# A change to a kernel

A Trainium2 kernel in Tile. Each change is traced through the code before it is run; then its result is given, and at the end why.

## The inputs

The reference program's inputs, by name, type and shape:

~~~text
x: float32 [32, 512, 128]
adj: float32 [32, 512, 512]
L0_gnn_W: float32 [128, 128]
L0_gnn_b: float32 [128]
L1_gnn_W_in: float32 [128, 128]
L1_gnn_b_in: float32 [128]
L1_gnn_W_out: float32 [128, 128]
L1_gnn_b_out: float32 [128]
L1_gnn_W_node: float32 [128, 128]
L1_gnn_b_node: float32 [128]
L1_gnn_W_upd: float32 [128, 384]
L1_gnn_b_upd: float32 [128]
L2_gnn_ws0: float32 [128, 128]
L2_gnn_bs0: float32 [128]
L2_gnn_wd0: float32 [128, 128]
L2_gnn_bd0: float32 [128]
L2_gnn_wn0: float32 [128, 128]
L2_gnn_bn0: float32 [128]
L2_gnn_wu0: float32 [384, 128]
L2_gnn_bu0: float32 [128]
L2_gnn_ws1: float32 [128, 128]
L2_gnn_bs1: float32 [128]
L2_gnn_wd1: float32 [128, 128]
L2_gnn_bd1: float32 [128]
L2_gnn_wn1: float32 [128, 128]
L2_gnn_bn1: float32 [128]
L2_gnn_wu1: float32 [384, 128]
L2_gnn_bu1: float32 [128]
L2_gnn_ws2: float32 [256, 128]
L2_gnn_bs2: float32 [128]
L2_gnn_wd2: float32 [256, 128]
L2_gnn_bd2: float32 [128]
L2_gnn_wn2: float32 [256, 128]
L2_gnn_bn2: float32 [128]
L2_gnn_wu2: float32 [384, 128]
L2_gnn_bu2: float32 [128]
L2_gnn_ws3: float32 [384, 128]
L2_gnn_bs3: float32 [128]
L2_gnn_wd3: float32 [384, 128]
L2_gnn_bd3: float32 [128]
L2_gnn_wn3: float32 [384, 128]
L2_gnn_bn3: float32 [128]
L2_gnn_wu3: float32 [384, 128]
L2_gnn_bu3: float32 [128]
L3_gnn_W_msg: float32 [128, 128]
L3_gnn_b_msg: float32 [128]
L3_gnn_W_ih: float32 [384, 128]
L3_gnn_b_ih: float32 [384]
L3_gnn_W_hh: float32 [384, 128]
L3_gnn_b_hh: float32 [384]
~~~

## The kernel

This version passes the check below. Parts that the changes do not touch are left out, as marked.

~~~python
import heapq
from contextlib import ExitStack
import numpy as np
import concourse.bacc as bacc
import concourse.bass as bass
import concourse.tile as tile
from concourse import mybir
from concourse._compat import with_exitstack
from concourse.bass_utils import run_bass_kernel_spmd
from concourse.masks import make_identity
F32 = mybir.dt.float32
AF = mybir.ActivationFunctionType
ALU = mybir.AluOpType
AX = mybir.AxisListType
P = 128
B, N, D = 32, 512, 128
NC = N // P
# ... lines 18 to 34 stand in the diff
W_L1_UPD = W_L1_NODE + D
W_L2 = []
_at = W_L1_UPD + 3 * D
for _k in L2_CHUNKS:
    W_L2.append((_at, _at + _k * 2 * D))
    _at += _k * 3 * D
W_L3_MSG = _at
W_L3_IH = W_L3_MSG + D
W_L3_HH = W_L3_IH + 3 * D
W_COLS = W_L3_HH + 3 * D
RAW_L2 = []
_at = 0
for _k in L2_CHUNKS:
    RAW_L2.append((_at, _at + _k * 3 * D))
    _at += (_k + 1) * 3 * D
# ... lines 50 to 58 stand in the diff
        self.uses = []
        self.left = 0
        self.slot = self.old = self.tile = None
    def ap(self):
        if self.tile is None:
            pool = self.plan.psum if self.kind == "bank" else self.plan.sb
            self.tile = pool.tile(list(self.shape), F32, name=self.name, tag=f"{self.kind}_{self.slot}", bufs=1)
        return self.tile
class Op:
    __slots__ = ("engine", "us", "land", "emit", "after", "next", "waits", "bufs", "batch", "rank", "later", "tail", "ready", "key", "yields", "opens", "closes")
class Plan:
# ... lines 70 to 74 left out
        self.sb, self.psum, self.places, self.kept = sb, psum, places, kept
        self.ops, self.tags = [], {}
        self.batch = 0
    def buf(self, kind, shape=(P, N), name=None):
        if kind in self.places:
            return Buf(self, f"{name or kind}_{self.batch}", kind, shape)
        made = self.tags.setdefault(kind, [])
        b = Buf(self, f"{kind}_{self.batch}", kind, shape)
        ring = RING.get(kind, SMALL)
        b.slot, b.old = len(made) % ring, made[-ring] if len(made) >= ring else None
        made.append(b)
        return b
    def bank(self, name):
        return self.buf("bank", name=f"ps_{name}")
    def op(self, engine, us, emit, reads=(), writes=(), kb=0.0, rank=None, later=0.0, yields=False, behind=()):
        o = Op()
        o.engine, o.us, o.land, o.emit, o.batch, o.rank, o.later = engine, us, 0.0, emit, self.batch, rank, later
        o.yields, o.opens, o.closes = yields, 0, 0
        if kb:
            o.us = max(self.ISSUE, kb / self.RATE)
            o.land = self.TRANSFER + kb / self.ALONE - o.us
        o.after, o.next, o.bufs = dict.fromkeys(behind, True), [], []
        for group, written in ((reads, False), (writes, True)):
            for item in group:
                buf, part = item if isinstance(item, tuple) else (item, None)
                if written and buf.old is not None:
                    for other, _, _ in buf.old.uses:
                        o.after[other] = True
                for other, p, w in buf.uses:
                    if (w or written) and other is not o and (part is None or p is None or part & p):
                        o.after[other] = True
                buf.uses.append((o, part, written))
                if buf not in o.bufs:
                    o.bufs.append(buf)
        self.ops.append(o)
        return o
    def way(self, first, last):
        first.opens += 1
        last.closes += 1
# ... lines 114 to 136 left out
        def event(at, what, o=None):
# ... lines 138 to 194 left out
    WARM, COLD, RISE, SHORT = 0.2225, 0.428, 3.5, 0.7
    def kept_warm(self, done, product, begin):
        banks = {x for o in done for x in o.bufs if x.kind == "bank"}
        out, at, cold = [], begin, self.RISE
        for o in done:
            if o.engine == "PE":
# ... lines 201 to 208 left out
                at = o.ready + o.us
# ... lines 210 to 216 left out
def gnn_stack(
# ... lines 218 to 223 left out
    raw: bass.AP,
    bcol: bass.AP,
    brow: bass.AP,
    out: bass.AP,
):
    nc = tc.nc
    const = ctx.enter_context(tc.tile_pool(name="const", bufs=1))
# ... lines 231 to 237 stand in the diff
    rf_sb = const.tile([P, len(ROW_OF) * 2 * D], F32, name="rf_sb")
    b1_sb = const.tile([P, 2], F32, name="b1_sb")
    cf_sb = const.tile([P, len(L2_CHUNKS)], F32, name="cf_sb")
    t_sb = const.tile([P, T_COLS], F32, name="t_sb")
    cg_sb = const.tile([P, 4], F32, name="cg_sb")
    ident = const.tile([P, P], F32, name="ident")
    neg_half = const.tile([P, 2 * NC], F32, name="neg_half")
    def wt(col, n=D):
        return w_sb[:, col:col + n]
# ... lines 247 to 253 stand in the diff
        return 0.07 + n / 1920
    def t_act(n, pointers=0):
        return 0.09 + 0.093 * pointers + n / 1150
    def t_pool(n):
        return 0.15 + n / 450
    def t_pow(n):
        return 0.45 + 0.157 * n
    def op(*args, **kwargs):
        return plan.op(*args, **kwargs)
    def first(name):
        return FIRST.index(name) if name in FIRST else None
    def const_buf(name, ap):
        b = Buf(plan, name, name, None)
        b.tile, b.slot = ap, 0
        return b
    W1, W2F, W3, CS, RS, RF, CF, TS, ID, NH, CG, B1 = (const_buf(n, t) for n, t in (
        ("w1", w_sb), ("w2", w_sb), ("w3", w_sb), ("c_sb", c_sb), ("r_sb", r_sb), ("rf_sb", rf_sb),
        ("cf_sb", cf_sb), ("t_sb", t_sb), ("ident", ident), ("neg_half", neg_half), ("cg_sb", cg_sb), ("b1_sb", b1_sb)))
# ... lines 272 to 281 stand in the diff
        return W_L2[i][1] + n * D if k == 2 else W_L2[i][0] + (2 * n + k) * D
    def t15(k):
        return t_sb[:, FIFTEEN + k * D:FIFTEEN + (k + 1) * D]
    def setup():
# ... lines 286 to 294 stand in the diff
        op("SP", 0.5, lambda: nc.sync.dma_start(c_sb, bcol), [], [CS], kb=9, rank=first("c"))
# ... lines 296 to 305 stand in the diff
        raws = []
        for i in (0, 2, 3):
            lo, hi = RAW_L2[i][0], RAW_L2[i + 1][0] if i == 2 else RAW_COLS if i == 3 else RAW_L2[2][0]
            buf = plan.buf("s8", (P, NC, N), f"raw{i}")
            op("SP", 0.5, lambda buf=buf, lo=lo, hi=hi: nc.sync.dma_start(
                buf.ap().rearrange("p c n -> p (c n)")[:, :hi - lo], raw[:, lo:hi]), [], [buf], kb=(hi - lo) / 2, rank=first(f"raw{i}"))
            raws += [(buf, lo)] * (2 if i == 0 else 1)
        op("SP", 0.5, lambda: nc.sync.dma_start(w_sb[:, W_L3_MSG:], w[:, first_l2:]), [], [W3], kb=(W_COLS - W_L3_MSG) / 2)
        def block(i, col):
            buf, lo = raws[i]
            return buf.ap().rearrange("p c n -> p (c n)")[:, col - lo:col - lo + D]
        for i, (k, (proj, upd)) in enumerate(zip(L2_CHUNKS, RAW_L2, strict=True)):
            part = [0, 2] * k + [1] * k
            buf = raws[i][0]
            for lo in range(0, 3 * k, NC):
# ... lines 321 to 326 left out
                at = W_L2[i][0] + lo * D
# ... lines 328 to 331 left out
            for j in range(2):
# ... lines 333 to 336 left out
                mm(ps, lambda t, j=j: t[:, j * D:(j + 1) * D],
                   lambda c=c0 + j: c_sb[:, c:c + 1].to_broadcast([P, P]),
                   lambda i=i, c=upd + 2 * j * D: block(i, c), D, True, True, [buf, CS])
            mm(ps, lambda t: t[:, 2 * D:2 * D + 1], lambda i=i, c=upd + D: block(i, c),
               lambda c=c0 + 2: c_sb[:, c:c + 1], 1, True, True, [buf, CS])
            op("DVE", 0.08, lambda ps=ps, i=i, c=c0 + 3: nc.vector.tensor_add(
                cf_sb[:, i:i + 1], ps.ap()[:, 2 * D:2 * D + 1], c_sb[:, c:c + 1]), [ps, CS], [(CF, {i})])
            if i == 1:
                op("DVE", 0.08, lambda ps=ps: nc.vector.tensor_copy(b1_sb, ps.ap()[:, :2]), [ps], [B1])
# ... lines 346 to 353 stand in the diff
                return t_sb[:, at + k * D:at + (k + 1) * D]
            combine(0, lambda o, p=b12, q=b11: nc.vector.tensor_sub(o, wt(p), wt(q)), [wbuf])
# ... lines 356 to 362 stand in the diff
            def part(z):
                return (TS, {FIFTEEN + z}) if isinstance(z, int) else (W2F, {LAYER_OF[z[1]]})
            def emit():
                if how == "neg":
                    nc.vector.scalar_tensor_tensor(at(dst), at(x), -1.0, at(y), op0=ALU.mult, op1=ALU.subtract)
                else:
                    nc.vector.tensor_tensor(at(dst), at(x), at(y), op=ALU.add if how == "add" else ALU.subtract)
# ... lines 370 to 382 left out
        weigh((2, 1), (2, 1), (0, 1), "add")
        weigh((1, 2), (1, 2), (0, 2), "add")
        weigh((1, 2), (1, 2), (1, 1), "add")
    def program(b):
        plan.batch = b
        def buf(tag, shape=(P, N), name=None):
            return plan.buf(tag, shape, name)
# ... lines 390 to 395 stand in the diff
            xo = buf("s2", rows_shape, "xo")
            id_half = buf("s2", (P, NC, P), "id_half")
            for k, by in enumerate((0.5, -0.5)):
                op("DVE", t_ts(P), lambda k=k, by=by: nc.vector.tensor_scalar_mul(id_half.ap()[:, k, :], ident, by), [ID], [(id_half, {k})])
            ps = plan.bank("gate")
            mm(ps, lambda t: t, lambda: wt(W_L3_HH + 2 * D), lambda: h3T.ap(), N, True, True, [h3T, W3])
            op("ACT", t_act(N, 1), lambda ps=ps: nc.scalar.activation(hn.ap(), ps.ap(), AF.Identity, bias=cg_sb[:, 2:3], scale=0.5), [ps, CG], [hn])
            for k in range(2):
                s, part = slice(k * H, (k + 1) * H), {k}
# ... lines 405 to 409 left out
            for k in range(2):
                s, part = slice(k * H, (k + 1) * H), {k}
                ps_r, ps_n, ps_z, *ps_o = (plan.bank("gate") for _ in range(5))
                def gate(ps, lo, col, m, start, stop, mpart=None, s=s):
                    mm(ps, lambda t: t[:, lo:lo + H], lambda: wt(col), lambda: m.ap()[:, s], H, start, stop,
                       [(m, mpart) if mpart else m, W3], later=3.0 * k)
                def act(dst, src, fn, cg=None, reads=(), part=part, s=s, **kw):
                    bias = {} if cg is None else {"bias": cg_sb[:, cg:cg + 1]}
# ... lines 418 to 425 left out
                op("DVE", t_tt(H), lambda s=s: nc.vector.scalar_tensor_tensor(
                    u.ap()[:, s], rp.ap()[:, s], 1.0, hn.ap()[:, s], op0=ALU.add, op1=ALU.mult), [(rp, part), hn], [(u, part)])
                op("DVE", t_tt(H), lambda s=s, ps_n=ps_n: nc.vector.tensor_add(u.ap()[:, s], u.ap()[:, s], ps_n.ap()[:, :H]),
                   [(u, part), ps_n], [(u, part)])
                act(zp, lambda ps_z=ps_z: ps_z.ap()[:, :H], AF.Tanh, 1, [ps_z], scale=0.5)
                act(n, lambda s=s: u.ap()[:, s], AF.Tanh, 3, [(u, part)])
                op("DVE", t_tt(H), lambda s=s: nc.vector.scalar_tensor_tensor(
                    q.ap()[:, s], zp.ap()[:, s], 1.0, h3T.ap()[:, s], op0=ALU.add, op1=ALU.mult), [(zp, part), h3T], [(q, part)])
                op("DVE", t_tt(H), lambda s=s: nc.vector.scalar_tensor_tensor(
                    nw.ap()[:, s], zp.ap()[:, s], -1.0, n.ap()[:, s], op0=ALU.add, op1=ALU.mult), [(zp, part), (n, part)], [(nw, part)])
# ... lines 436 to 440 left out
                    op("DVE", t_tt(D), lambda c=2 * k + j, ps=ps_o[j]: nc.vector.tensor_add(
                        xo.ap()[:, c, :], x3.ap()[:, c, :], ps.ap()[:, :D]), [x3, ps_o[j]], [(xo, {2 * k + j})])
                op("SP", 0.4, lambda k=k: nc.sync.dma_start(out[b][:, 2 * k:2 * k + 2, :], xo.ap()[:, 2 * k:2 * k + 2, :]),
                   [(xo, {2 * k, 2 * k + 1})], [], kb=H / 2)
        xt, a, aT = buf("s2", rows_shape, "x"), buf("s8", (P, NC, N), "a"), buf("s8", (P, NC, N), "aT")
        sums = buf("sums", (P, 2 * NC))
        pieces = NC if b == 0 else 2
        def load(dst, src, kb, rank, behind=()):
# ... lines 449 to 464 left out
            op("DVE", 0.08, lambda: nc.vector.tensor_scalar_add(v8.ap()[:, 0:NC], mv.ap()[:, :, 1], LN_EPS), [mv], [(v8, {0})])
            return mv
        def normed_by_chunk(xin, out_tag):
            v8, inv, nb = buf("v8", (P, 2 * NC)), buf("sc", (P, 3 * NC)), buf("nb", (P, NC))
            mv = moments(xin, v8)
            op("POOL", t_pow(NC), lambda: nc.gpsimd.tensor_tensor(inv.ap()[:, :NC], v8.ap()[:, :NC], neg_half[:, :NC], op=ALU.pow),
               [(v8, {0}), NH], [(inv, {0})])
            h, stat = buf("s2", rows_shape, out_tag), sums
            for c in range(NC):
                at, mark = NC + c, 1 + c
                op("DVE", t_tt(N), lambda c=c: nc.vector.tensor_reduce(stat.ap()[:, c:c + 1], a.ap()[:, c, :], AX.X, ALU.add),
                   [(a, {c})], [(stat, {c})])
                op("DVE", 0.08, lambda c=c, at=at: nc.vector.tensor_scalar_add(v8.ap()[:, at:at + 1], stat.ap()[:, c:c + 1], 1.0),
                   [(stat, {c})], [(v8, {mark})])
                op("POOL", t_pow(1), lambda at=at: nc.gpsimd.tensor_tensor(
                    inv.ap()[:, at:at + 1], v8.ap()[:, at:at + 1], neg_half[:, :1], op=ALU.pow), [(v8, {mark}), NH], [(inv, {mark})])
                op("DVE", 0.08, lambda c=c: nc.vector.tensor_mul(
                    inv.ap()[:, 2 * NC + c:2 * NC + c + 1], inv.ap()[:, c:c + 1], inv.ap()[:, NC + c:NC + c + 1]),
                   [(inv, {0, mark})], [(inv, {mark + NC})])
                op("DVE", 0.08, lambda c=c: nc.vector.scalar_tensor_tensor(
                    nb.ap()[:, c:c + 1], mv.ap()[:, c, 0:1], -1.0, inv.ap()[:, 2 * NC + c:2 * NC + c + 1], op0=ALU.mult, op1=ALU.mult),
                   [mv, (inv, {mark + NC})], [(nb, {c})])
                op("ACT", t_act(D, 2), lambda c=c: nc.scalar.activation(
                    h.ap()[:, c, :], xin.ap()[:, c, :], AF.Relu, bias=nb.ap()[:, c:c + 1],
                    scale=inv.ap()[:, 2 * NC + c:2 * NC + c + 1]), [xin, (nb, {c}), (inv, {mark + NC})], [(h, {c})])
            return h, inv
        def normed(xin, out_tag, extra=None):
# ... lines 492 to 497 left out
            inv = buf("sc", (P, 3 * NC))
            op("POOL", t_pow(n), lambda: nc.gpsimd.tensor_tensor(inv.ap()[:, :n], v8.ap()[:, :n], neg_half[:, :n], op=ALU.pow),
               [v8, NH], [(inv, {0})])
            at = 0
            if extra:
                at = 2 * NC
                op("DVE", 0.08, lambda: nc.vector.tensor_mul(inv.ap()[:, at:at + NC], inv.ap()[:, 0:NC], inv.ap()[:, NC:2 * NC]),
                   [(inv, {0})], [(inv, {1})])
            nb = buf("nb", (P, NC))
            op("DVE", 0.08, lambda: nc.vector.scalar_tensor_tensor(nb.ap(), mv.ap()[:, :, 0], -1.0, inv.ap()[:, at:at + NC],
                                                                   op0=ALU.mult, op1=ALU.mult), [mv, inv], [nb])
            h = buf("s2", rows_shape, out_tag)
            for c in range(NC):
                op("ACT", t_act(D, 2), lambda c=c: nc.scalar.activation(
# ... lines 512 to 518 stand in the diff
                    "p c (b s) -> p c b s", b=NC) if len(m.shape) == 3 else m.ap().rearrange("p (c b s) -> p c b s", c=NC, b=NC)),
               [m], [blk])
            bounce = buf(f"turn_{name}", rows_shape)
            def away(k):
                if bounce.tile is None:
                    bounce.tile = dram.tile([P, NC, P], F32, name=bounce.name, tag=f"{bounce.kind}_{bounce.slot}", bufs=1)
                nc.sync.dma_start(bounce.tile[:, k, :].rearrange("(b s) n -> s b n", b=NC), blk.ap()[k * P // NC:(k + 1) * P // NC])
# ... lines 526 to 533 stand in the diff
        def transposed(h, name):
            if at_ends:
                ps, hT = plan.bank("t"), buf("s2", name=name)
                for c in range(NC):
                    op("PE", 0.109, lambda c=c: nc.tensor.transpose(ps.ap()[:, c * P:(c + 1) * P], h.ap()[:, c, :], ident),
                       [(h, {c}), ID], [(ps, {c})])
# ... lines 540 to 544 left out
        def aggregate(ps, feats, lo, m, start=True, stop=True):
            for c in range(NC):
                mm(ps, lambda t: t, lambda c=c: feats.ap()[:, c, lo:lo + D], lambda c=c: m.ap()[:, c, :], N,
                   start and c == 0, stop and c == NC - 1, [(feats, {c}), (m, {c})])
        def linear_t(ps, cols, rhs, wbuf, start=True, stop=True):
            for k, (col, r) in enumerate(zip(cols, rhs, strict=True)):
                mm(ps, lambda t: t, lambda col=col: wt(col), lambda r=r: r.ap(), N, start and k == 0,
                   stop and k == len(rhs) - 1, [r, wbuf])
        def linear_rows(ps, cols, lhs, wbuf):
            for c in range(NC):
                for k, (col, m) in enumerate(zip(cols, lhs, strict=True)):
                    mm(ps, lambda t, c=c: t[:, c * D:(c + 1) * D], lambda m=m, c=c: m.ap()[:, c * P:(c + 1) * P],
                       lambda col=col: wt(col), D, k == 0, k == len(lhs) - 1, [m, wbuf])
        def paired_rows(nodes, wcols, wbuf, bias, bbuf, col):
            sd = buf("s4", (P, NC, 2 * D), "sd")
            for h in range(NC // 2):
                ps = plan.bank("sd")
                for j in range(2):
                    c = 2 * h + j
                    for k, nk in enumerate(nodes):
                        mm(ps, lambda t, j=j: t[:, j * 2 * D:(j + 1) * 2 * D],
                           lambda nk=nk, c=c: nk.ap()[:, c * P:(c + 1) * P],
                           lambda k=k: wt(wcols + k * 2 * D, 2 * D), 2 * D, k == 0, k == len(nodes) - 1, [nk, wbuf])
                part = (sd, set(range(4 * h, 4 * h + 4)))
                op("DVE", t_tt(N), lambda ps=ps, h=h: nc.vector.tensor_add(
# ... lines 570 to 578 stand in the diff
            def half(m, k):
                return m.ap()[:, k * H:(k + 1) * H]
            def t(k):
                return t_sb[:, at + k * D:at + (k + 1) * D]
            def dve(o, a, b, reads, writes, sub=False, behind=()):
                op("DVE", t_tt(H), lambda: nc.vector.tensor_tensor(o(), a(), b(), op=ALU.subtract if sub else ALU.add), reads, writes, behind=behind)
# ... lines 585 to 596 left out
            def product(ps, k, lhs, rhs, reads, behind=()):
                for j in range(2):
                    op("PE", t_mm(D), lambda j=j: nc.tensor.matmul(
                        ps.ap()[:, k * H + j * D:k * H + (j + 1) * D], lhs()[:, j * P:(j + 1) * P], rhs(),
                        start=True, stop=True), reads, [ps], behind=behind)
# ... lines 602 to 608 left out
            op("DVE", t_tt(N), lambda: nc.vector.tensor_add(
                pair(dv)(), pair(ev)(), t_sb[:, None, None, at + 4 * D:at + 5 * D].to_broadcast([P, 2, 2, D])), [ev, (TS, {at + 4})], [dv])
# ... lines 611 to 619 left out
            op("DVE", t_tt(N), lambda: nc.vector.tensor_add(
                ev.ap(), bank_b.ap()[:, None, :H].to_broadcast([P, 2, H]), ev.ap()), [bank_b, ev], [ev])
# ... lines 622 to 626 left out
        def fifteen(f1, shares):
            H = N // 2
            if at_ends:
                pst, f1r = plan.bank("t"), buf("s2", rows_shape, "f1r")
                for c in range(NC):
                    op("PE", 0.109, lambda c=c: nc.tensor.transpose(pst.ap()[:, c * P:(c + 1) * P], f1.ap()[:, c * P:(c + 1) * P], ident),
                       [f1, ID], [(pst, {c})])
# ... lines 634 to 647 left out
            def half(m, i):
                return (lambda: m.ap()[:, i * H:(i + 1) * H]), (m, {i})
# ... lines 650 to 653 left out
            def bank_half(ps, i):
                return (lambda: ps.ap()[:, i * H:(i + 1) * H]), ps
            def dve(o, x, y, sub=False, n=H):
                op("DVE", t_tt(n), lambda: nc.vector.tensor_tensor(o[0](), x[0](), y[0](), op=ALU.subtract if sub else ALU.add), [x[1], y[1]], [o[1]])
            def kept(o, x):
                op("ACT", t_act(H), lambda: nc.scalar.copy(o[0](), x[0]()), [x[1]], [o[1]])
            def product(o, data, weight, wbuf, first):
                op("PE", t_mm(H), lambda: nc.tensor.matmul(o[0](), weight(), data[0](), start=first, stop=True, skip_group_check=True), [data[1], wbuf], [o[1]])
            def plain(k, o):
                return lambda: wt(third(k, o)), (W2F, {LAYER_OF[o]})
            def made(k):
                return lambda: t15(k), (TS, {FIFTEEN + k})
# ... lines 666 to 672 left out
            op("DVE", t_tt(N), lambda: nc.vector.tensor_add(
                col.ap().rearrange("p (k n) -> p k n", k=2), ge.ap()[:, :, :H], ge.ap()[:, :, H:]), [ge], [col])
# ... lines 675 to 677 left out
            A, Bc, C, E, Dc, F = (bank_half(banks[k], i) for k, i in ((0, 0), (1, 0), (2, 0), (2, 1), (3, 0), (3, 1)))
# ... lines 679 to 701 left out
            op("DVE", t_tt(H), lambda: nc.vector.scalar_tensor_tensor(
                result(0, 2)[0](), E[0](), -1.0, yv[0](), op0=ALU.mult, op1=ALU.subtract), [E[1], yv[1]], [result(0, 2)[1]])
# ... lines 704 to 711 left out
            dve(result(1, 0), bb, A, True)
            product(Bc, src(2, 1), *plain(2, 1), False)
            dve(result(1, 1), np8, Bc, True)
            product(F, src(2, 0), *made(5), False)
            dve(result(0, 1), v, F, True)
            for k in range(2):
# ... lines 718 to 725 stand in the diff
                op("ACT", 0.73, lambda c=c: nc.scalar.activation(
                    sq.ap(), a.ap()[:, c, :], AF.Copy, accum_out=sums.ap()[:, c:c + 1]), [(a, {c})], [sq, (sums, {c})])
            op("DVE", 0.08, lambda: nc.vector.tensor_scalar_add(v8.ap()[:, NC:], sums.ap()[:, :NC], 1.0), [(sums, set(range(NC)))], [(v8, {1})])
        hr, inv0 = normed_by_chunk(xt, "h") if b < 1 else normed(xt, "h", degree)
        diag = buf("s2", rows_shape, "diag")
# ... lines 731 to 749 stand in the diff
        linear_rows(ps0, [W_L0], [agg], (W1, {0}))
        z, y = buf("s2", name="z"), buf("s2", name="y")
        for c in range(NC):
            op("DVE", t_tt(D, 1), lambda c=c: nc.vector.scalar_tensor_tensor(
                z.ap()[:, c * D:(c + 1) * D], ps0.ap()[:, c * D:(c + 1) * D], inv0.ap()[:, NC + c:NC + c + 1],
                r_sb[:, R_L0:R_L0 + D], op0=ALU.mult, op1=ALU.add), [ps0, inv0, (RS, {0})], [(z, {c})])
        tt(y, lambda: nc.vector.scalar_tensor_tensor(y.ap(), z.ap(), 0.01, z.ap(), op0=ALU.mult, op1=ALU.max), N, [z])
        x1 = buf("s2", rows_shape, "xr")
        tt(x1, lambda: nc.vector.tensor_add(flat(x1), flat(xt), y.ap()), N, [xt, y])
        h1, _ = normed(x1, "h")
# ... lines 760 to 763 left out
        zn, en, node = (buf("s2", name=k) for k in ("zn", "en", "node"))
        op("ACT", t_act(N, 1), lambda: nc.scalar.activation(en.ap(), psn.ap(), AF.Exp, bias=c_sb[:, C_L1_NODE:C_L1_NODE + 1]), [psn, CS], [en])
        op("ACT", t_act(N, 1), lambda: nc.scalar.activation(zn.ap(), psn.ap(), AF.Identity, bias=c_sb[:, C_L1_NODE:C_L1_NODE + 1]), [psn, CS], [zn])
        op("DVE", t_ts(N), lambda: nc.vector.tensor_scalar(en.ap(), en.ap(), 1.0, -1.0, op0=ALU.min, op1=ALU.add), [en], [en])
        tt(node, lambda: nc.vector.tensor_max(node.ap(), zn.ap(), en.ap()), N, [zn, en])
        rep = buf("s4", (P, NC, 2 * D), "rep")
        for h in range(2):
            s, part, halves = slice(2 * h, 2 * h + 2), {2 * h, 2 * h + 1}, set(range(4 * h, 4 * h + 4))
            op("ACT", t_act(N), lambda s=s: nc.scalar.activation(rep.ap()[:, s, :], io.ap()[:, s, :], AF.Exp), [(io, halves)], [(rep, part)])
            op("DVE", t_ts(N), lambda s=s: nc.vector.tensor_scalar(rep.ap()[:, s, :], rep.ap()[:, s, :], 1.0, -1.0, op0=ALU.min, op1=ALU.add),
               [(rep, part)], [(rep, part)])
            op("DVE", t_tt(N), lambda s=s: nc.vector.tensor_max(rep.ap()[:, s, :], rep.ap()[:, s, :], io.ap()[:, s, :]),
               [(rep, part), (io, halves)], [(rep, part)])
        psi = plan.bank("agg")
        aggregate(psi, rep, 0, aT)
        agg_in = buf("s2", name="agg_in")
        op("ACT", t_act(N), lambda: nc.scalar.copy(agg_in.ap(), psi.ap()), [psi], [agg_in])
        pso = plan.bank("agg")
        aggregate(pso, rep, D, a)
# ... lines 783 to 795 stand in the diff
            op("ACT", 0.73, lambda c=c: nc.scalar.activation(
                sq.ap(), aT.ap()[:, c, :], AF.Copy, accum_out=sums.ap()[:, NC + c:NC + c + 1]), [(aT, {c})], [sq, (sums, {NC + c})])
            for s, m in ((0, a), (1, aT)):
                op("ACT", 0.73, lambda c=c, s=s, m=m: nc.scalar.activation(
                    sq.ap(), m.ap()[:, c, :], AF.Square, accum_out=stat.ap()[:, s * NC + c:s * NC + c + 1]), [(m, {c})], [sq, (stat, {s * NC + c})])
        inv, invT = buf("inv", (P, 32)), buf("invT", (P, 32))
        op("POOL", 0.2, lambda: nc.gpsimd.memset(inv.ap()[:, 4 * NC:], 0.0), [], [(inv, {2})])
        op("DVE", 0.08, lambda: nc.vector.tensor_scalar_max(stat.ap(), stat.ap(), NORM_EPS * NORM_EPS), [stat], [stat])
# ... lines 804 to 810 left out
        def spread(to, k):
            d = bounce.tile
            nc.sync.dma_start(to.ap().rearrange("p s n -> p (s n)"),
                              bass.AP(tensor=d.tensor, offset=d.offset + k * 2 * N, ap=[[0, P], [1, 2 * N]]))
# ... lines 815 to 821 left out
        h2, _ = normed(x2, "h")
        f0 = transposed(h2, "f0")
        f = f0
        def of_halves(t):
            return (lambda k, o: t.ap()[:, 2 * k:2 * k + 2, o * D:(o + 1) * D]), (lambda k, o: (t, {4 * k + o, 4 * k + 2 + o}))
        for i, (wsd, wn) in enumerate(W_L2):
            f_new = buf("s2", name=f"f{i + 1}")
            if i == 1:
                share([second_features])
                to, *later = fifteen(f, shares)
                op("ACT", t_act(N, 1), lambda to=to, f_new=f_new: nc.scalar.activation(f_new.ap(), to.ap(), AF.Tanh, bias=cf_sb[:, 1:2]),
                   [to, (CF, {1})], [f_new])
                f = f_new
# ... lines 835 to 841 stand in the diff
            linear_t(ps, [wn, wn + 2 * D] if i == 3 else [wn], [f, f0] if i == 3 else [f], (W2F, {i}), stop=False)
            order = [(0, 0), (1, 1), (1, 0), (0, 1)] if i == 3 else [(0, 0), (1, 0), (0, 1), (1, 1)]
            for h, o in order:
                m, lo = ((aT, 0), (a, D))[o]
                for c in (2 * h, 2 * h + 1):
                    mm(ps, lambda t: t, lambda c=c, lo=lo, sd=sd: sd.ap()[:, c, lo:lo + D], lambda c=c, m=m: m.ap()[:, c, :], N,
                       False, (h, o) == order[-1] and c % 2 == 1, [(sd, {2 * c + o}), (m, {c})])
            to = ps
            if i == 2:
                third_started = plan.ops[-1]
            if i > 1:
                to = later[i - 2]
                op("DVE", t_tt(N), lambda ps=ps, to=to: nc.vector.tensor_add(to.ap(), ps.ap(), to.ap()), [ps, to], [to])
            end = op("ACT", t_act(N, 1), lambda to=to, i=i, f_new=f_new: nc.scalar.activation(f_new.ap(), to.ap(), AF.Tanh, bias=cf_sb[:, i:i + 1]),
                     [to, (CF, {i})], [f_new])
            if i == 0:
                second_features = end
# ... lines 859 to 882 stand in the diff
        mT = buf("s2", name="mT")
        if b == B - 1:
            gates_turned(x3, h3T, msg, aT2, mT)
            return
# ... lines 887 to 921 stand in the diff
        for _ in range(n):
            nc.tensor.matmul(ps[:, :P], ident, ident, start=True, stop=True)
    setup()
# ... lines 925 to 928 left out
def kernel(**inputs):
# ... lines 930 to 940 left out
            raw += [s.T, d.T]
        raw += [n.T for n in rows(g[f"L2_gnn_wn{i}"])] + rows(g[f"L2_gnn_wu{i}"])
    cols = [g["L1_gnn_b_node"]]
# ... lines 944 to 951 stand in the diff
        "adjt": by_partition(g["adj"].transpose(0, 2, 1)),
        "w": np.ascontiguousarray(np.concatenate(w, axis=1)),
        "raw": np.ascontiguousarray(np.concatenate(raw, axis=1)),
        "bcol": np.ascontiguousarray(np.stack(cols, axis=1)),
        "brow": np.ascontiguousarray(np.concatenate(line)),
# ... lines 957 to 964 left out
~~~

## The check

Each version is built for the chip and then run in the instruction-level simulator with its race detector on. The run must end, and the outputs must be finite and agree with the reference within bounds. A version can fail by a data race, a semaphore race, a deadlock, NaN or inf, wrong values, a read of memory that it has not written, or a refusal by the build. The simulator fills memory that was never written with NaN and refuses most reads of bytes that still belong to an earlier tile. Tile gives a tile its slot at its first write; tiles of one tag take their slots in the order in which the code first writes them, while other ready work may be reordered; a deadlock over slots is found when the kernel is built.

## Change 1, to the kernel above

~~~diff
--- before.py
+++ after.py
@@ -18,17 +18,16 @@
 LN_EPS = 1e-5
 NORM_EPS = 1e-12
 L2_CHUNKS = (1, 1, 2, 3)
-PERIOD = 35.0
-ENDING = 1.5
+PERIOD = 37.0
+ENDING = -3.5
 SMALL = 8
-OWN = 32
 FIRST = ["x0", "a0", "aT0", "c", "raw0", "w1", "r1", "raw2", "raw3", "x1", "a1", "aT1", "x2", "a2", "aT2"]
-SEVEN = {"last": 0 * 5 * D, "gates": 1 * 5 * D}
-FIFTEEN = 5 * D * len(SEVEN)
+GATES = 5 * D
+FIFTEEN = GATES + 4 * D
 T_COLS = FIFTEEN + 6 * D
 LAYER_OF = (2, 3, 1)
 ROW_OF = {0: 0, 2: 1, 3: 2}
-RING = {"inv": 4, "invT": 4}
+RING = {"inv": 4, "invT": 4, "turn_turned": 16}
 W_L0 = 0
 W_L1_IO = W_L0 + D
 W_L1_NODE = W_L1_IO + 2 * D
@@ -50,9 +49,10 @@
 RAW_COLS = _at
 C_L1_NODE, C_L2 = 0, 1
 C_L3 = C_L2 + 4 * len(L2_CHUNKS)
-C_COLS = C_L3 + 6
-R_L0, R_L1_IO, R_L1_UPD, R_L3_MSG, R_L3_G, R_L3_HRZ = (k * D for k in (0, 1, 3, 4, 5, 9))
-R_COLS = 9 * D
+C_L1_UPD = C_L3 + 6
+C_COLS = C_L1_UPD + 1
+R_L0, R_L1_IO, R_L3_MSG = (k * D for k in (0, 1, 3))
+R_COLS = 4 * D
 class Buf:
     def __init__(self, plan, name, kind, shape):
         self.plan, self.name, self.kind, self.shape = plan, name, kind, shape
@@ -231,7 +231,7 @@
     sb = ctx.enter_context(tc.tile_pool(name="sb", bufs=1))
     psum = ctx.enter_context(tc.tile_pool(name="psum", bufs=1, space=bass.MemoryType.PSUM))
     dram = ctx.enter_context(tc.tile_pool(name="dram", bufs=1, space=bass.MemoryType.DRAM))
-    plan = Plan(sb, psum, {"bank": 8, "s2": 39, "s4": 5, "s8": 9}, {"bank": 0, "s2": 5, "s4": 0, "s8": 0})
+    plan = Plan(sb, psum, {"bank": 8, "s2": 36, "s4": 5, "s8": 10}, {"bank": 0, "s2": 4, "s4": 0, "s8": 0})
     w_sb = const.tile([P, W_COLS], F32, name="w_sb")
     c_sb = const.tile([P, C_COLS], F32, name="c_sb")
     r_sb = const.tile([P, R_COLS], F32, name="r_sb")
@@ -247,7 +247,7 @@
     def along(buf_ap, col, n, reps):
         return buf_ap[:, None, col:col + n].to_broadcast([P, reps, n])
     def t_mm(n):
-        return n * 0.00166 + 0.0085
+        return n * 0.00166 + (0.0123 if n <= P else 0.0094)
     def t_tt(n, pointers=0):
         return 0.065 + 0.058 * pointers + n / 960
     def t_ts(n):
@@ -272,10 +272,8 @@
     def mm(ps, out_of, lhs, rhs, n, start, stop, reads, later=0.0):
         op("PE", t_mm(n), lambda: nc.tensor.matmul(out_of(ps.ap()), lhs(), rhs(), start=start, stop=stop),
            reads, [ps], later=later)
-    def blocks(site):
-        if site == "gates":
-            return [c + k * D for c in (W_L3_HH, W_L3_IH) for k in range(2)], W3, (r_sb, R_L3_G), (RS, {2})
-        return [W_L2[3][0] + (2 * k + o) * D for k in (2, 0) for o in range(2)], (W2F, {3}), (rf_sb, ROW_OF[3] * 2 * D), RF
+    LAST = [W_L2[3][0] + (2 * k + o) * D for k in (2, 0) for o in range(2)]
+    BOTH = [c + k * D for c in (W_L3_HH, W_L3_IH) for k in range(2)]
     def third(k, o):
         i = LAYER_OF[o]
         n = 0 if i == 1 else 1
@@ -286,9 +284,8 @@
         op("POOL", 1.0, lambda: make_identity(nc, ident), [], [ID])
         op("POOL", 0.2, lambda: nc.gpsimd.memset(neg_half, -0.5), [], [NH])
         first_l2 = W_L2[0][0]
-        def spread(lo, hi, to=None):
-            return lambda: nc.sync.dma_start(
-                r_sb[:, lo:hi] if to is None else to.ap()[:, :hi - lo], bass.AP(tensor=brow.tensor, offset=brow.offset + lo, ap=[[0, P], [1, hi - lo]]))
+        def spread(lo, hi):
+            return lambda: nc.sync.dma_start(r_sb[:, lo:hi], bass.AP(tensor=brow.tensor, offset=brow.offset + lo, ap=[[0, P], [1, hi - lo]]))
         op("AQ", 0.5, lambda: nc.scalar.dma_start(w_sb[:, :D], w[:, :D]), [], [(W1, {0})], kb=64)
         op("AQ", 0.5, lambda: nc.scalar.dma_start(
             r_sb[:, :D], bass.AP(tensor=brow.tensor, offset=brow.offset, ap=[[0, P], [1, D]])), [], [(RS, {0})], kb=64)
@@ -296,10 +293,6 @@
         op("SP", 0.5, lambda: nc.sync.dma_start(w_sb[:, D:first_l2], w[:, D:first_l2]), [], [(W1, {1})], kb=(first_l2 - D) / 2, rank=first("w1"))
         op("SP", 0.5, spread(D, R_L3_MSG), [], [(RS, {1})], kb=(R_L3_MSG - D) / 2, rank=first("r1"))
         op("SP", 0.5, spread(R_L3_MSG, R_COLS), [], [(RS, {2})], kb=(R_COLS - R_L3_MSG) / 2)
-        hrz = plan.buf("s2", (P, N), "hrz")
-        op("SP", 0.5, spread(R_L3_HRZ, R_L3_HRZ + 2 * D, hrz), [], [hrz], kb=D)
-        op("DVE", 0.4, lambda: nc.vector.tensor_add(r_sb[:, R_L3_G:R_L3_G + 2 * D], r_sb[:, R_L3_G:R_L3_G + 2 * D], hrz.ap()[:, :2 * D]),
-           [(RS, {2}), hrz], [(RS, {2})])
         op("DVE", 0.08, lambda: nc.vector.tensor_copy(cg_sb[:, 2:4], c_sb[:, C_L3 + 2:C_L3 + 4]), [CS], [CG])
         op("DVE", 0.08, lambda: nc.vector.tensor_add(cg_sb[:, 0:2], c_sb[:, C_L3:C_L3 + 2], c_sb[:, C_L3 + 4:C_L3 + 6]), [CS], [CG])
         op("DVE", 0.08, lambda: nc.vector.tensor_scalar_mul(cg_sb[:, 0:3], cg_sb[:, 0:3], 0.5), [CG], [CG])
@@ -346,8 +339,7 @@
             else:
                 op("ACT", t_act(2 * D), lambda ps=ps, r=ROW_OF[i]: nc.scalar.copy(
                     rf_sb[:, r * 2 * D:(r + 1) * 2 * D], ps.ap()[:, :2 * D]), [ps], [RF])
-        for site, at in SEVEN.items():
-            (b11, b12, b21, b22), wbuf, (bias, c), bbuf = blocks(site)
+        for at, (b11, b12, b21, b22), wbuf in ((0, LAST, (W2F, {3})), (GATES, BOTH, W3)):
             def combine(k, fn, reads, at=at):
                 op("DVE", t_tt(D), lambda: fn(t_sb[:, at + k * D:at + (k + 1) * D]), reads, [(TS, {at + k})])
             def t(k, at=at):
@@ -356,7 +348,8 @@
             combine(1, lambda o, p=b22, t=t: nc.vector.tensor_sub(o, wt(p), t(0)), [wbuf, (TS, {at})])
             combine(2, lambda o, p=b22, q=b12: nc.vector.tensor_sub(o, wt(p), wt(q)), [wbuf])
             combine(3, lambda o, p=b21, t=t: nc.vector.tensor_sub(o, wt(p), t(1)), [wbuf, (TS, {at + 1})])
-            combine(4, lambda o, m=bias, c=c: nc.vector.tensor_sub(o, m[:, c:c + D], m[:, c + D:c + 2 * D]), [bbuf])
+        m, c = rf_sb, ROW_OF[3] * 2 * D
+        op("DVE", t_tt(D), lambda: nc.vector.tensor_sub(t_sb[:, 4 * D:5 * D], m[:, c:c + D], m[:, c + D:c + 2 * D]), [RF], [(TS, {4})])
         def weigh(dst, x, y, how):
             def at(z):
                 return t15(z) if isinstance(z, int) else wt(third(*z))
@@ -390,6 +383,64 @@
         def flat(t):
             return t.ap().rearrange("p c d -> p (c d)")
         rows_shape = (P, NC, D)
+        def tt(dst, fn, n, reads):
+            return op("DVE", t_tt(n), fn, reads, [dst])
+        def gates(h3T, mT):
+            H = N // 2
+            (b11, _, b21, b22), bank = BOTH, {}
+            s12, s34 = (buf("s2", name=k) for k in ("s12", "s34"))
+            hn, r, z, p1, d, n, y, w = (buf("s2", name=k) for k in ("hn", "r", "z", "p1", "d", "n", "y", "w"))
+            def half(m, k):
+                return (lambda: m.ap()[:, k * H:(k + 1) * H]), (m, {k})
+            def bank_half(name, k):
+                ps = bank[name]
+                return (lambda: ps.ap()[:, k * H:(k + 1) * H]), ps
+            def dve(o, x, y, sub=False):
+                op("DVE", t_tt(H), lambda: nc.vector.tensor_tensor(o[0](), x[0](), y[0](), op=ALU.subtract if sub else ALU.add), [x[1], y[1]], [o[1]])
+            def product(o, data, weight, wbuf, first):
+                op("PE", t_mm(H), lambda: nc.tensor.matmul(o[0](), weight(), data[0](), start=first, stop=True, skip_group_check=True), [data[1], wbuf], [o[1]])
+            def plain(col):
+                return lambda: wt(col), W3
+            def made(k):
+                return lambda: t_sb[:, GATES + k * D:GATES + (k + 1) * D], (TS, {GATES + k})
+            h0, h1, m0, m1 = half(h3T, 0), half(h3T, 1), half(mT, 0), half(mT, 1)
+            s1, s2, s3, s4 = half(s12, 0), half(s12, 1), half(s34, 0), half(s34, 1)
+            dve(s3, h0, h1, True)
+            bank["n"] = plan.bank("gate")
+            mm(bank["n"], lambda t: t, lambda: wt(W_L3_HH + 2 * D), h3T.ap, N, True, True, [h3T, W3])
+            op("ACT", t_act(N, 1), lambda: nc.scalar.activation(hn.ap(), bank["n"].ap(), AF.Identity, bias=cg_sb[:, 2:3], scale=0.5), [bank["n"], CG], [hn])
+            dve(s1, h1, m1)
+            dve(s2, s1, h0, True)
+            dve(s4, m0, s2, True)
+            for k in "abc":
+                bank[k] = plan.bank("seven")
+            A, Bc, C = bank_half("a", 0), bank_half("b", 0), bank_half("c", 0)
+            P1, D1, E1 = half(p1, 0), half(d, 0), half(d, 1)
+            product(A, h0, *plain(b11), True)
+            op("ACT", t_act(H), lambda: nc.scalar.copy(P1[0](), A[0]()), [A[1]], [P1[1]])
+            product(Bc, s2, *made(1), True)
+            product(C, s1, *made(0), True)
+            dve(D1, Bc, P1)
+            product(A, m0, *plain(b21), False)
+            op("ACT", t_act(H, 1), lambda: nc.scalar.activation(half(r, 0)[0](), A[0](), AF.Tanh, bias=cg_sb[:, 0:1], scale=0.5), [A[1], CG], [(r, {0})])
+            product(Bc, s3, *made(2), False)
+            dve(E1, Bc, P1)
+            dve(half(z, 1), C, E1)
+            product(Bc, m1, *made(3), False)
+            dve(half(r, 1), Bc, P1)
+            op("ACT", t_act(H, 1), lambda: nc.scalar.activation(half(r, 1)[0](), half(r, 1)[0](), AF.Tanh, bias=cg_sb[:, 0:1], scale=0.5), [(r, {1}), CG], [(r, {1})])
+            product(C, s4, *plain(b22), False)
+            dve(half(z, 0), C, D1)
+            op("ACT", t_act(N, 1), lambda: nc.scalar.activation(z.ap(), z.ap(), AF.Tanh, bias=cg_sb[:, 1:2], scale=0.5), [z, CG], [z])
+            bank["i"] = plan.bank("gate")
+            mm(bank["i"], lambda t: t, lambda: wt(W_L3_IH + 2 * D), mT.ap, N, True, True, [mT, W3])
+            tt(hn, lambda: nc.vector.scalar_tensor_tensor(hn.ap(), r.ap(), 1.0, hn.ap(), op0=ALU.add, op1=ALU.mult), N, [r, hn])
+            tt(n, lambda: nc.vector.tensor_add(n.ap(), hn.ap(), bank["i"].ap()), N, [hn, bank["i"]])
+            op("ACT", t_act(N, 1), lambda: nc.scalar.activation(n.ap(), n.ap(), AF.Tanh, bias=cg_sb[:, 3:4]), [n, CG], [n])
+            tt(w, lambda: nc.vector.tensor_sub(w.ap(), h3T.ap(), n.ap()), N, [h3T, n])
+            tt(w, lambda: nc.vector.scalar_tensor_tensor(w.ap(), z.ap(), 1.0, w.ap(), op0=ALU.add, op1=ALU.mult), N, [z, w])
+            tt(y, lambda: nc.vector.scalar_tensor_tensor(y.ap(), w.ap(), 0.5, n.ap(), op0=ALU.mult, op1=ALU.add), N, [w, n])
+            return y
         def gates_turned(x3, h3T, msg, aT2, mT):
             H = N // 2
             hn, rp, zp, u, n, q, nw = (buf("s2", name=k) for k in ("hn", "rp", "zp", "u", "n", "q", "nw"))
@@ -512,7 +563,7 @@
                     h.ap()[:, c, :], xin.ap()[:, c, :], AF.Relu, bias=nb.ap()[:, c:c + 1],
                     scale=inv.ap()[:, at + c:at + c + 1]), [xin, nb, inv], [(h, {c})])
             return h, inv
-        def turned(m, name):
+        def turned(m, name, quiet=False):
             blk, mT = buf("s2", rows_shape, "blk"), buf("s2", rows_shape, name)
             op("DVE", t_tt(N), lambda: nc.vector.transpose(
                 blk.ap().rearrange("p b (c r) -> p c b r", c=NC), m.ap().rearrange(
@@ -526,8 +577,22 @@
             for k in range(NC):
                 op("SP", 0.4, lambda k=k: away(k), [blk], [(bounce, {k})], kb=64)
             back = op("SP", 0.4, lambda: nc.sync.dma_start(mT.ap(), bounce.tile), [bounce], [mT], kb=256)
-            plan.way(m.uses[0][0], back)
+            if not quiet:
+                plan.way(m.uses[0][0], back)
             return mT
+        def added_rows(x, m, quiet=False):
+            o = buf("s2", rows_shape, "xr")
+            if at_ends:
+                ps = plan.bank("t")
+                for c in range(NC):
+                    op("PE", 0.109, lambda c=c: nc.tensor.transpose(ps.ap()[:, c * P:(c + 1) * P], m.ap()[:, c * P:(c + 1) * P], ident),
+                       [m, ID], [(ps, {c})])
+                tt(o, lambda: nc.vector.tensor_add(flat(o), ps.ap(), flat(x)), N, [x, ps])
+            else:
+                t = turned(m, "last" if quiet else "turned", quiet)
+                tt(o, lambda: nc.vector.tensor_add(o.ap().rearrange("p c (a r) -> p c a r", a=NC), turned_cols(t), x.ap().rearrange("p c (a r) -> p c a r", a=NC)),
+                   N, [x, t])
+            return o
         def turned_cols(mT):
             return mT.ap().rearrange("p a (c r) -> p c a r", c=NC)
         at_ends = b < 2 or b >= B - 1
@@ -570,9 +635,9 @@
                     sd.ap()[:, 2 * h:2 * h + 2, :], ps.ap().rearrange("p (j v) -> p j v", j=2),
                     along(bias, col, 2 * D, 2)), [ps, bbuf], [part])
             return sd
-        def seven(site, x1, x2, dst, part, behind):
-            at = SEVEN[site]
-            (b11, b12, b21, b22), wbuf, (bias, bc), bbuf = blocks(site)
+        def seven(x1, x2, dst, part, behind):
+            at = 0
+            (b11, b12, b21, b22), wbuf, (bias, bc), bbuf = LAST, (W2F, {3}), (rf_sb, ROW_OF[3] * 2 * D), RF
             H = N // 2
             s13, s24, ev, dv, xx = (buf("s2", (P, 2, H), k) for k in ("s13", "s24", "ev", "dv", "xx"))
             bank_a, bank_b, bank_c, bank_d = (plan.bank("seven") for _ in range(4))
@@ -718,8 +783,6 @@
                 op("DVE", t_tt(N, 1), lambda k=k: nc.vector.scalar_tensor_tensor(
                     f2p.ap(), shares.ap()[:, k, :], b1_sb[:, k:k + 1], f2p.ap(), op0=ALU.mult, op1=ALU.add), [shares, B1, f2p], [f2p])
             return f2p, c2, c3
-        def tt(dst, fn, n, reads, engine="DVE"):
-            return op(engine, t_tt(n), fn, reads, [dst])
         def degree(v8):
             sq = buf("s2", name="sq")
             for c in range(NC):
@@ -731,19 +794,26 @@
         def own(k, n):
             t = aT.ap()
             blocks = bass.AP(tensor=t.tensor, offset=t.offset + k * (N + P), ap=[list(t.ap[0]), [N + P, n], [1, P]])
-            own_engine.tensor_tensor(diag.ap()[:, k:k + n, :], blocks, ident[:, None, :].to_broadcast([P, n, P]), op=ALU.add)
-        n = NC if b else 1
-        own_engine, own_name = (nc.vector, "DVE") if b < OWN else (nc.gpsimd, "POOL")
-        for k in range(0, NC, n):
-            op(own_name, t_tt(n * P) if b < OWN else t_pool(n * P), lambda k=k, n=n: own(k, n), [(aT, set(range(k, k + n))), ID], [(diag, set(range(k, k + n)))])
+            return blocks, ident[:, None, :].to_broadcast([P, n, P])
+        def own_blocks():
+            return own(0, NC)[0]
+        if b:
+            op("ACT", t_act(N), lambda: nc.scalar.copy(diag.ap(), own_blocks()), [aT], [diag])
+            op("DVE", t_tt(N), lambda: nc.vector.tensor_tensor(own_blocks(), diag.ap(), own(0, NC)[1], op=ALU.add), [diag, ID], [aT])
+        else:
+            for k in range(NC):
+                op("DVE", t_tt(P), lambda k=k: nc.vector.tensor_tensor(diag.ap()[:, k:k + 1, :], *own(k, 1), op=ALU.add), [(aT, {k}), ID], [(diag, {k})])
         psh = plan.bank("agg")
-        for c in range(NC):
+        for c in range(NC if b == 0 else 0):
             for lo, hi in ((0, c * P), (c * P, (c + 1) * P), ((c + 1) * P, N)):
                 if lo == hi:
                     continue
                 mm(psh, lambda t, lo=lo, hi=hi: t[:, lo:hi], lambda c=c: hr.ap()[:, c, :],
                    (lambda c=c: diag.ap()[:, c, :]) if lo == c * P else (lambda c=c, lo=lo, hi=hi: aT.ap()[:, c, lo:hi]),
                    hi - lo, c == 0 and lo == 0, c == NC - 1 and hi == N, [(hr, {c}), (diag if lo == c * P else aT, {c})])
+        if b:
+            aggregate(psh, hr, 0, aT)
+            op("ACT", t_act(N), lambda: nc.scalar.copy(own_blocks(), diag.ap()), [diag], [aT])
         agg = buf("s2", name="agg")
         op("ACT", t_act(N), lambda: nc.scalar.copy(agg.ap(), psh.ap()), [psh], [agg])
         ps0 = plan.bank("lin")
@@ -783,13 +853,10 @@
         agg_out = buf("s2", name="agg_out")
         op("ACT", t_act(N), lambda: nc.scalar.copy(agg_out.ap(), pso.ap()), [pso], [agg_out])
         psu = plan.bank("upd")
-        linear_rows(psu, [W_L1_UPD, W_L1_UPD + D, W_L1_UPD + 2 * D], [agg_in, node, agg_out], (W1, {1}))
-        u1, y1 = buf("s2", name="u1"), buf("s2", name="y1")
-        tt(u1, lambda: nc.vector.tensor_add(u1.ap().rearrange("p (c v) -> p c v", c=NC), psu.ap().rearrange("p (c v) -> p c v", c=NC),
-                                            along(r_sb, R_L1_UPD, D, NC)), N, [psu, (RS, {1})])
-        op("ACT", t_act(N), lambda: nc.scalar.activation(y1.ap(), u1.ap(), AF.Tanh), [u1], [y1])
-        x2 = buf("s2", rows_shape, "xr")
-        tt(x2, lambda: nc.vector.tensor_add(flat(x2), flat(x1), y1.ap()), N, [x1, y1])
+        linear_t(psu, [W_L1_UPD, W_L1_UPD + D, W_L1_UPD + 2 * D], [agg_in, node, agg_out], (W1, {1}))
+        y1 = buf("s2", name="y1")
+        op("ACT", t_act(N, 1), lambda: nc.scalar.activation(y1.ap(), psu.ap(), AF.Tanh, bias=c_sb[:, C_L1_UPD:C_L1_UPD + 1]), [psu, CS], [y1])
+        x2 = added_rows(x1, y1)
         stat = buf("stat2", (P, 2 * NC))
         sq = buf("s2", name="sq")
         for c in range(NC):
@@ -835,7 +902,7 @@
                 continue
             if i == 3:
                 sd = buf("s4", (P, NC, 2 * D), "sd")
-                seven("last", f0, f, *of_halves(sd), [third_started])
+                seven(f0, f, *of_halves(sd), [third_started])
             else:
                 sd = paired_rows([f], wsd, (W2F, {i}), rf_sb, RF, ROW_OF[i] * 2 * D)
             ps = plan.bank("agg")
@@ -859,24 +926,13 @@
             if i == 2:
                 third_features = end
             f = f_new
-        x3 = buf("s2", rows_shape, "xr")
-        if at_ends:
-            pst = plan.bank("t")
-            for c in range(NC):
-                op("PE", 0.109, lambda c=c: nc.tensor.transpose(pst.ap()[:, c * P:(c + 1) * P], f.ap()[:, c * P:(c + 1) * P], ident),
-                   [f, ID], [(pst, {c})])
-            tt(x3, lambda: nc.vector.tensor_add(flat(x3), flat(x2), pst.ap()), N, [x2, pst])
-        else:
-            f4 = turned(f, "f4r")
-            tt(x3, lambda: nc.vector.tensor_add(
-                x3.ap().rearrange("p c (a r) -> p c a r", a=NC), x2.ap().rearrange("p c (a r) -> p c a r", a=NC), turned_cols(f4)),
-               N, [x2, f4])
+        x3 = added_rows(x2, f)
         h3, _ = normed(x3, "h")
         h3T = transposed(h3, "hT")
         psm = plan.bank("msg")
         linear_rows(psm, [W_L3_MSG], [h3T], W3)
         msg = buf("s2", rows_shape, "msg")
-        messages = tt(msg, lambda: nc.vector.tensor_add(msg.ap(), psm.ap().rearrange("p (c v) -> p c v", c=NC), along(r_sb, R_L3_MSG, D, NC)),
+        tt(msg, lambda: nc.vector.tensor_add(msg.ap(), psm.ap().rearrange("p (c v) -> p c v", c=NC), along(r_sb, R_L3_MSG, D, NC)),
            N, [psm, (RS, {2})])
         aT2 = buf("s8", (P, NC, N), "aT2")
         load(aT2, adjt[b], 1024, "again", [third_features])
@@ -887,35 +943,8 @@
         psa = plan.bank("agg")
         aggregate(psa, msg, 0, aT2)
         op("ACT", t_act(N), lambda: nc.scalar.activation(mT.ap(), psa.ap(), AF.Tanh), [psa], [mT])
-        g, gn = buf("s4", (P, NC, 2 * D), "g"), buf("s4", (P, NC, 2 * D), "gn")
-        def fields(chunks, which):
-            return {2 * c + k for c in chunks for k in which}
-        seven("gates", h3T, mT, lambda k, o: g.ap()[:, 2 * k:2 * k + 2, o * D:(o + 1) * D],
-              lambda k, o: (g, fields((2 * k, 2 * k + 1), (o,))), [messages])
-        for h in range(2):
-            ps = plan.bank("gate")
-            for m, col, k in ((h3T, W_L3_HH + 2 * D, 1), (mT, W_L3_IH + 2 * D, 0)):
-                for j in range(2):
-                    blk, to = slice((2 * h + j) * P, (2 * h + j + 1) * P), slice((2 * j + k) * D, (2 * j + k + 1) * D)
-                    mm(ps, lambda t, to=to: t[:, to], lambda m=m, blk=blk: m.ap()[:, blk], lambda col=col: wt(col), D, True, True, [m, W3])
-            op("DVE", t_tt(N), lambda ps=ps, h=h: nc.vector.tensor_add(
-                gn.ap()[:, 2 * h:2 * h + 2, :], ps.ap().rearrange("p (j v) -> p j v", j=2), along(r_sb, R_L3_G + 2 * D, 2 * D, 2)),
-               [ps, RS], [(gn, fields((2 * h, 2 * h + 1), (0, 1)))])
-        for k in range(0, NC, 2):
-            s, part = slice(k, k + 2), (g, fields((k, k + 1), (0, 1)))
-            op("ACT", t_act(N), lambda s=s: nc.scalar.activation(g.ap()[:, s, :], g.ap()[:, s, :], AF.Tanh, scale=0.5), [part], [part])
-        def gate(k):
-            return (g if k < 2 else gn).ap()[:, :, k % 2 * D:(k % 2 + 1) * D]
-        def column(k):
-            return g if k < 2 else gn, fields(range(NC), (k % 2,))
-        u, n, q, w, xo = (buf("s2", rows_shape, k) for k in ("u", "n", "q", "w", "xo"))
-        tt(u, lambda: nc.vector.scalar_tensor_tensor(u.ap(), gate(0), 1.0, gate(3), op0=ALU.add, op1=ALU.mult), N, [column(0), column(3)])
-        tt(u, lambda: nc.vector.scalar_tensor_tensor(u.ap(), u.ap(), 0.5, gate(2), op0=ALU.mult, op1=ALU.add), N, [u, column(2)])
-        op("ACT", t_act(N), lambda: nc.scalar.activation(n.ap(), u.ap(), AF.Tanh), [u], [n])
-        tt(q, lambda: nc.vector.scalar_tensor_tensor(q.ap(), gate(1), 1.0, h3.ap(), op0=ALU.add, op1=ALU.mult), N, [column(1), h3])
-        tt(w, lambda: nc.vector.scalar_tensor_tensor(w.ap(), gate(1), -1.0, n.ap(), op0=ALU.add, op1=ALU.mult), N, [column(1), n])
-        tt(q, lambda: nc.vector.tensor_sub(q.ap(), q.ap(), w.ap()), N, [q, w])
-        tt(xo, lambda: nc.vector.scalar_tensor_tensor(xo.ap(), q.ap(), 0.5, x3.ap(), op0=ALU.mult, op1=ALU.add), N, [q, x3])
+        new = gates(h3T, mT)
+        xo = added_rows(x3, new, True)
         op("SP", 0.4, lambda: nc.sync.dma_start(out[b], xo.ap()), [xo], [], kb=256, yields=True)
     def idle_products(slot, n):
         ps = psum.tile([P, N], F32, name="ps_idle", tag=f"bank_{slot}", bufs=1)
@@ -944,8 +973,8 @@
     for i in range(4):
         cols += [g[f"L2_gnn_b{k}{i}"] for k in "sdnu"]
     ih, hh = g["L3_gnn_b_ih"], g["L3_gnn_b_hh"]
-    cols += [ih[:D], ih[D:2 * D], hh[2 * D:], ih[2 * D:], hh[:D], hh[D:2 * D]]
-    line = [g["L0_gnn_b"], g["L1_gnn_b_in"], g["L1_gnn_b_out"], g["L1_gnn_b_upd"], g["L3_gnn_b_msg"], ih, hh[2 * D:], hh[:2 * D]]
+    cols += [ih[:D], ih[D:2 * D], hh[2 * D:], ih[2 * D:], hh[:D], hh[D:2 * D], g["L1_gnn_b_upd"]]
+    line = [g["L0_gnn_b"], g["L1_gnn_b_in"], g["L1_gnn_b_out"], g["L3_gnn_b_msg"]]
     arrays = {
         "x": by_partition(g["x"]),
         "adj": by_partition(g["adj"]),
~~~

### Trace

1. Hunks in order.
- Constants: schedule numbers; `GATES` = 640, `FIFTEEN` = 1152; ring `turn_turned` of 16.
- `C_L1_UPD` = 23, `C_COLS` = 24; `R_COLS` = 512, `R_L3_MSG` = 384.
- Plan places: `s2` 39 to 36, `s8` 9 to 10.
- `t_mm` estimate.
- `blocks` becomes `LAST`, `BOTH`.
- `spread` loses `to`; the `hrz` load and its add go.
- Combine loop at 0 and 640; column block 4 of `t_sb` written apart.
- New `tt` position, new `gates`: PSUM banks n, a, b, c, i.
- `turned` gains `quiet`; new `added_rows`.
- `seven` is fixed to the last layer.
- `own`: for b > 0 the diagonal blocks of `aT` are edited in place and overwritten again.
- Layer 1 update through `linear_t`, bias from `c_sb`.
- `x3` and `xo` through `added_rows`; old gates removed.
- Host `cols` and `line`.

2. Space. One `s2` slot is 512 × 4 = 2048 bytes, one `s8` slot 8192. The change is −6144 + 8192 = +2048. `r_sb` falls from 1152 to 512 columns, −2560 bytes; `t_sb` from 2048 to 1920 columns, −512; `c_sb` gains 4. The net is about −1 KiB per partition, so space shrinks.

3. Host layout. `C_L3` = 1 + 16 = 17; six gate columns are 17 to 22 and `L1_gnn_b_upd` lands in 23, which is `C_L1_UPD`. `line` is L0, in, out, msg at 0, 128, 256, 384. `spread(D, R_L3_MSG)` covers 128 to 384 and `spread(R_L3_MSG, R_COLS)` covers 384 to 512. All of `r_sb` is loaded, and the offsets match.

4. `t_sb`. At 0 the loop writes blocks 0 to 3 with parts {0..3}; the separate line writes `t_sb[:, 4 * D:5 * D]` with part {4}, which `seven` reads as `(TS, {at + 4})`. At 640 it writes 640 to 1152, read by `made(k)` with parts {640 + k}. `FIFTEEN` starts at 1152, so the ranges abut without overlap.

5. The seven products of `gates`. With a = `b11`, b = `b12`, c = `b21`, d = `b22` (hidden r, hidden z, input r, input z): T0 = b − a, T1 = d − b + a, T2 = d − b, T3 = c − T1. Data: s1 = h1 + m1, s2 = s1 − h0, s3 = h0 − h1, s4 = m0 − s2.
- `P1` = h0·a; bank A then adds m0·c, which is r for half 0.
- `r` half 1 = s2·T1 + s3·T2 + m1·T3 + h0·a. Coefficient of h0: −T1 + T2 + a = 0. Of h1: T1 − T2 = a. Of m1: T1 + T3 = c. Right.
- `z` half 1 = s1·T0 + s2·T1 + s3·T2 + h0·a. h0: 0. h1: T0 + T1 − T2 = b. m1: T0 + T1 = d. Right.
- `z` half 0 = s1·T0 + s4·d + s2·T1 + h0·a. h1 and m1: T0 − d + T1 = 0. h0: d − T1 + a = b. m0: d. Right.

6. PSUM flags in `gates`. Each of a, b, c holds one group in columns 0 to 256; the first product has `first` True and the later ones False. No second start clears bits in those banks. The Trainium skill, PSUM — Partial Sum Buffer, allows a synchronised read of a partial sum inside a group, and it warns that two engines on one bank collide. The reads by `dve` and the `P1` copy go through tile operands, and Tile serialises two engines on one bank. Each `dve` has one PSUM input: `Bc` or `C` with `P1`, `E1` or `D1` in SBUF. Legal.

7. Gate arithmetic. `cg_sb` holds half of (ih_r + hh_r), half of (ih_z + hh_z), half of hh_n, and ih_n. So `r` = tanh(pre/2) and sigmoid = (1 + r)/2. `hn` = (h·W + b)/2, times (1 + r), is sigmoid times the hidden term. `n` = tanh(that + bank i + ih_n). `y` = 0.5(1 + z)(h − n) + n, the gated update. Both halves of `r`, `z` and `d` are written before the whole-tile reads. This matches the formulas of `gates_turned`.

8. `added_rows`. At the ends four fp32 transposes fill `ps` and one add reads it: x1 or x2 in rows plus the turned tile. Elsewhere `turned` bounces through `turn_turned` (six uses a batch, ring 16) or `turn_last` (ring `SMALL` = 8); `plan.op` orders a write after `buf.old.uses`. `m` has two dims, which the second `rearrange` branch handles as it did for `f`. `at_ends` is assigned before the first call. `linear_t` yields features on partitions, so the per-partition bias column is the right form.

9. `own` for b = 0. `diag[:, k]` = block k of `aT` plus `ident`; `range(NC if b == 0 else 0)` runs the split matmuls as before and `aT` stays intact.

10. `own` for b = 1, and equally a middle batch and b = 31. Does the first line keep the original? `nc.scalar.copy(diag.ap(), own_blocks())` puts the four original diagonal blocks (offsets 0, 640, 1280, 1920, 128 wide; last end 2048) into `diag`. `tensor_tensor(own_blocks(), diag.ap(), own(0, NC)[1], op=ALU.add)` writes original + identity into `aT` and leaves `diag` alone. `aggregate(psh, hr, 0, aT)` then sums over A + I, as the old split form did. `nc.scalar.copy(own_blocks(), diag.ap())` restores the original. `diag` is not written in between, so later readers (`aggregate(psi, rep, 0, aT)`, the Square and Copy sums, layer 2) see the plain adjacency.

11. Ordering of those accesses. The plan records the add and the restore with writes `[aT]`, part None, so each follows every earlier use of `aT` and precedes every later one: restore after the four matmuls, later readers after the restore. The degree sums read `a`, not `aT`. The hand-built pattern keeps `t.tensor` and `t.ap[0]`, so it names the tile's own tensor with dim 0 intact, and its later steps stay inside the 2048-element row, as the Trainium skill, SBUF — State Buffer, requires. It was formerly only a read and is now also a destination. Both DVE inputs start at partition 0. The operands are fp32 SBUF, legal on ScalarE and VectorE.

12. Slots. `s2` has three fewer places; `gates` adds ten `s2` buffers where the old path took five in `seven` and five after, and it drops two `s4`. The lines that assign places are left out.

13. Weighing. No certain fault was found: indices, the product algebra, the PSUM flags and the biases all close. The riskiest new access is the in-place write of `aT` through `own_blocks()`; it is closed by the restoring `nc.scalar.copy(own_blocks(), diag.ap())` with writes `[aT]`, issued after `aggregate(psh, hr, 0, aT)`. A possible slot shortage at 36 places ranks next and cannot be formed from the printed code. The version is expected to pass.

Verdict before the run: it passes the check (chance of passing: 80 in 100).

### Result

The version passed the check. It also gave the right result on a Trainium2 chip.

## Why change 1 passed

A near version deadlocked:

~~~text
DeadlockException: Deadlock detected!
Tile xr_0_537 (needed by I-538, InstTensorTensor from kernel.py::590) is waiting for a slot of tag 's2_26' of pool 'sb' (bufs=1); all of that tag's slots are held by y_0_248.
If the tiles on a line above must be live at the same time, raise bufs= for their tag or give some of them another tag.
  line 990, in kernel: with tile.TileContext(nc) as tc:
~~~

From that version to this one:

~~~diff
--- before.py
+++ after.py
@@ -944,6 +944,6 @@
         aggregate(psa, msg, 0, aT2)
         op("ACT", t_act(N), lambda: nc.scalar.activation(mT.ap(), psa.ap(), AF.Tanh), [psa], [mT])
-        y = gates(h3T, mT)
-        xo = added_rows(x3, y, True)
+        new = gates(h3T, mT)
+        xo = added_rows(x3, new, True)
         op("SP", 0.4, lambda: nc.sync.dma_start(out[b], xo.ap()), [xo], [], kb=256, yields=True)
     def idle_products(slot, n):
~~~

The weak spot was a name. `program` already has `z, y = buf("s2", name="z"), buf("s2", name="y")` for layer 0, and its operations are deferred: `op` only stores `emit`. The lambdas of `tt(y, lambda: ...scalar_tensor_tensor(y.ap(), z.ap(), ...))` and `tt(x1, lambda: nc.vector.tensor_add(flat(x1), flat(xt), y.ap()), N, [xt, y])` read `y` when they run, after `program` has bound its last value.

The deciding rule comes from the code and Python's closures: a lambda sees the latest binding, while the `reads` and `writes` lists captured the buffer at once. With `y = gates(h3T, mT)` the plan records the layer 0 buffer, but the instructions open and write the gates' tile. That tile then holds its place from layer 0 until its last reader at the end of the batch, while the plan still treats the place as free.

The message fits: `xr_0_537`, needed by a tensor-tensor instruction, waits for `s2_26`, held by `y_0_248`, whose low number suggests an early opening. Likely this `xr` is one that the gates depend on, so neither side can move; both buffers are named "y", but in that version no printed lambda of batch 0 opens the layer 0 buffer any more, so the holder is the gates' tile.

`new = gates(h3T, mT)` leaves `y` bound to the layer 0 buffer. The `y` inside `gates` is local to that function.

The trace in hindsight. The trace reached the outcome without testing the line that separates it from the deadlock: no step asked whether the name receiving `gates(h3T, mT)` rebinds a variable that earlier lambdas read. Steps 5 to 7, 10 and 11 (algebra, flags, restore of `aT`) carried the forecast and recount correctly but for two clauses. Step 6's "Each `dve` has one PSUM input" holds for five of the nine `dve` calls in `gates`; the four that form `s1` to `s4` read SBUF alone. Step 7 counts `d` among the whole-tile reads, but `d` is read by halves only. Step 8's "x1 or x2" leaves out `x3`, to which `xo` adds.

Step 2 holds: "`c_sb` gains 4" and "about −1 KiB" recount correctly. Step 12 compares unevenly in "ten `s2` buffers where the old path took five in `seven` and five after": it omits `xo`, and outside the ends `blk` and `mT`, from `added_rows`, so 11 or 13.

Step 12 rested on left-out lines. The pass settles that 36 places suffice; the chip run confirms the values.

To carry over. Where operations are recorded as lambdas and emitted later, check each newly assigned name in the enclosing function against the names that earlier lambdas read without a default argument. A rebinding makes the emitted instruction use another buffer than the one the plan recorded.
